# A change to a kernel

A Trainium2 kernel in Tile for eight cores. Each change is traced through the code before it is run; then its result is given, and at the end why.

## The inputs

From the reference program:

~~~python
kernel_name = 'mk_xattn_seq_d1_seqx_r2_40f633'
~~~

The reference program's inputs, by name, type and shape, before any split over the cores:

~~~text
x: bfloat16 [2, 2048, 640]
ctx_2048: bfloat16 [2, 154, 1024]
fside_S_0: bfloat16 [2048]
L0_xattn_W_q: bfloat16 [640, 640]
L0_xattn_W_k: bfloat16 [1024, 640]
L0_xattn_W_v: bfloat16 [1024, 640]
L0_xattn_W_k_ip: bfloat16 [1024, 640]
L0_xattn_W_v_ip: bfloat16 [1024, 640]
L0_xattn_W_out: bfloat16 [640, 640]
L0_xattn_b_out: bfloat16 [640]
~~~

## The kernel

This version passes the check below.

~~~python
from concourse import mybir
import concourse.bass as bass
from concourse.libnrt import PhysicalAddress, get_dma_mask_from_physical, logical_to_physical_core_id
F32 = mybir.dt.float32
BF = mybir.dt.bfloat16
AF = mybir.ActivationFunctionType
ALU = mybir.AluOpType
AX = mybir.AxisListType
ET = mybir.EngineType
EPS2 = 1e-24
LNS = 2.0 ** 20
SCALE = 32 ** -0.5
ZMIN, ZMAX = 1e-6, 1e15
FIRST = {2: (0, 1), 3: (1, 0)}
RNMAX = (EPS2 * LNS) ** -0.5
GROUPS = [list(range(8))]
QUARTER = ("core_b", "hbm")
def input_shard_spec():
    return {
        "x": ("core_a", QUARTER, None),
        "ctx_2048": ("core_a", None, None),
        "fside_S_0": (QUARTER,),
        "L0_xattn_W_k": (None, QUARTER),
        "L0_xattn_W_v": (None, QUARTER),
        "L0_xattn_W_k_ip": (None, QUARTER),
        "L0_xattn_W_v_ip": (None, QUARTER),
    }
def _phys(arm, rank):
    base = arm.logical - arm.logical % 8
    return logical_to_physical_core_id(base + rank, arm.node_id_4, trn_type="TRN2")
def kernel(tc, ins, outs):
    nc = tc.nc
    out = outs[0]
    x = ins["x"].rearrange("b s c -> (b s) c").rearrange("(p k) c -> p k c", k=4)
    ctx = ins["ctx_2048"].rearrange("b t e -> (b t) e")
    out_t = out.rearrange("b s c -> (b s) c").rearrange("(r p k) c -> p r k c", p=128, k=4)
    with (
        tc.sbuf_pool(name="const", bufs=1) as cp,
        tc.sbuf_pool(name="work", bufs=2) as wp,
        tc.sbuf_pool(name="prod", bufs=8) as ep,
        tc.sbuf_pool(name="exact", bufs=1) as fp,
        tc.psum_pool(name="psc", bufs=2) as psc,
        tc.psum_pool(name="pgm", bufs=2) as pgm,
        tc.psum_pool(name="pgl", bufs=1) as pgl,
        tc.psum_pool(name="pvz", bufs=1) as pvz,
        tc.psum_pool(name="pmi", bufs=1) as pmi,
        tc.manual_schedule(engines={ET.PE, ET.Activation, ET.DVE, ET.Pool, ET.SP}),
    ):
        def ct(shape, dt, name):
            return cp.tile(shape, dt, name=name)
        V, A, T, P = nc.vector, nc.scalar, nc.tensor, nc.gpsimd
        ctxm = ct([128, 1024], BF, "ctxm")
        ctxl = ct([26, 1024], BF, "ctxl")
        wk, wv, wki, wvi = (ct([128, 8, 160], BF, n) for n in ("wk", "wv", "wki", "wvi"))
        wq = ct([128, 5, 640], BF, "wq")
        wout = ct([128, 5, 640], BF, "wout")
        xs = ct([128, 4, 640], BF, "xs")
        mask = ct([128, 4], BF, "mask")
        nc.sync.dma_start(out=ctxm[:], in_=ctx[0:128, :])
        nc.scalar.dma_start(out=ctxl[:], in_=ctx[128:154, :])
        wkv = lambda n: ins["L0_xattn_W_" + n].rearrange("(p k) c -> p k c", k=8)
        wq_t = ins["L0_xattn_W_q"].rearrange("(p k) c -> p k c", k=5)
        nc.sync.dma_start(out=wk[:], in_=wkv("k"))
        nc.sync.dma_start(out=wv[:], in_=wkv("v"))
        nc.sync.dma_start(out=xs[:], in_=x)
        nc.sync.dma_start(out=wq[:, :, 0:256], in_=wq_t[:, :, 0:256])
        nc.sync.dma_start(out=wq[:, :, 256:384], in_=wq_t[:, :, 256:384])
        warm = ct([128, 512], BF, "warm")
        V.memset(warm[:], 0.0)
        ident = ct([128, 128], BF, "ident")
        P.memset(ident[:], 0.0)
        P.affine_select(out=ident[:], in_=ident[:], compare_op=ALU.not_equal, fill=1.0,
                        base=0, pattern=[[-1, 128]], channel_multiplier=1)
        ones = ct([128, 1], BF, "ones")
        kbd = ct([128, 5, 128], BF, "kbd")
        kip = ct([128, 5, 16], BF, "kip")
        vipt = ct([128, 480], BF, "vipt")
        gbd = ct([128, 128], BF, "gbd")
        bdv = ct([128, 5, 148], BF, "bdv")
        g2ml = ct([128, 32], BF, "g2ml")
        bdone = ct([128, 4], BF, "bdone")
        vmm = ct([128, 20, 37], BF, "vmm")
        V.memset(ones[:], 1.0)
        ipn = ct([128, 160], BF, "ipn")
        esel = ct([128, 8], BF, "esel")
        for n in range(2):
            V.tensor_tensor(esel[:, 4 * n:4 * n + 4], ident[:, 64 * n + 28:64 * n + 32], ident[:, 64 * n + 60:64 * n + 64], ALU.add)
        for t in (kbd, kip, vipt, gbd, g2ml, bdone):
            V.memset(t[:], 0.0)
        zsel = ct([128, 4], BF, "zsel")
        V.tensor_copy(zsel[:], ident[:, 22:128:32])
        for j in range(4):
            V.memset(bdone[32 * j:32 * j + 22, j:j + 1], 1.0)
            V.memset(gbd[32 * j:32 * j + 22, 32 * j + 22:32 * j + 23], 1.0)
        V.memset(g2ml[:, 22:23], 1.0)
        P.memset(bdv[:], 0.0)
        P.memset(vmm[:, :, 36:37], 1.0)
        for j in range(4):
            P.memset(bdv[32 * j:32 * j + 22, :, 37 * j + 36:37 * j + 37], 1.0)
        A.preload_act_table_set("natural_log_exp_and_others")
        one26 = ct([26, 128], BF, "one26")
        V.memset(one26[:], 1.0)
        sel = ct([22, 4, 32], BF, "sel")
        V.memset(sel[:], 0.0)
        V.tensor_copy(sel[:, :, 0:22], ident[0:22, 0:22].unsqueeze(1).to_broadcast([22, 4, 22]))
        junk = ct([26, 1024], BF, "junk")
        ssq = ct([26, 1], F32, "ssq")
        A.activation(junk[:], ctxl[:], AF.Square, accum_out=ssq[:])
        pw = psc.tile([128, 512], F32, name="sc")
        for _ in range(8):
            T.matmul(pw[:], lhsT=warm[:, 0:128], rhs=warm[:], start=True, stop=True)
        ctxT = ct([128, 8, 154], BF, "ctxT")
        ptm = [p.tile([128, 2, 128], BF, name=n) for p, n in ((psc, "sc"), (pgl, "gl"), (psc, "sc"), (pmi, "mi"))]
        ptl = pgm.tile([128, 8, 26], BF, name="gm")
        for k in range(8):
            T.transpose(ptl[:, k, :], ctxl[:, k::8], ident[0:26, 0:26])
        V.tensor_copy(ctxT[:, :, 128:154], ptl[:])
        for k in range(8):
            T.transpose(ptm[k // 2][:, k % 2, :], ctxm[:, k::8], ident[:])
            if k % 2:
                (A.copy if k % 4 == 3 else V.tensor_copy)(ctxT[:, k - 1:k + 1, 0:128], ptm[k // 2][:])
        kA = ct([128, 150], BF, "kA")
        kB = ct([32, 150], BF, "kB")
        vms = ct([128, 160], BF, "vms")
        vls = ct([22, 160], BF, "vls")
        V.tensor_scalar(ssq[:], ssq[:], EPS2, None, ALU.max)
        rip = ct([26, 1], F32, "rip")
        A.activation(rip[:], ssq[:], AF.Ln, scale=LNS)
        A.activation(rip[:], rip[:], AF.Exp, scale=-0.5)
        rsel = ct([26, 4], BF, "rsel")
        V.tensor_scalar(rsel[:], ident[0:26, 22:26], rip[:], LNS ** 0.5, ALU.mult, ALU.mult)
        pk = pvz.tile([128, 150], F32, name="vza")
        for k in range(8):
            T.matmul(pk[:], lhsT=wk[:, k, 0:128], rhs=ctxT[:, k, 0:150], start=k == 0, stop=k == 7)
        V.tensor_copy(kA[:], pk[:])
        pv = psc.tile([128, 160], F32, name="sc")
        for k in range(8):
            T.matmul(pv[:], lhsT=ctxT[:, k, 0:128], rhs=wv[:, k, :], start=k == 0, stop=k == 7)
        A.copy(vms[:], pv[:])
        p4 = pvz.tile([128, 160], F32, name="vzb")
        for k in range(8):
            for c0, w, lhsT, rhs in ((0, 22, ctxT[:, k, 128:150], wv[:, k, :]), (96, 32, wk[:, k, 128:160], ctxT[:, k, 0:150])):
                T.matmul(p4[c0:c0 + w, 0:rhs.shape[-1]], lhsT=lhsT, rhs=rhs, start=k == 0, stop=k == 7, skip_group_check=True,
                         tile_position=(0, c0))
        V.tensor_copy(vls[:], p4[0:22, :])
        A.copy(kB[:], p4[96:128, 0:150])
        pgx = pgm.tile([22, 26], F32, name="gm")
        for k in range(8):
            T.matmul(pgx[:], lhsT=ctxT[:, k, 128:150], rhs=ctxT[:, k, 128:154], start=k == 0, stop=k == 7)
        prip = pmi.tile([128, 4], F32, name="mi")
        T.matmul(prip[:], lhsT=one26[:], rhs=rsel[:], start=True, stop=True)
        pg = pgm.tile([128, 154], F32, name="gm")
        for k in range(8):
            T.matmul(pg[:], lhsT=ctxT[:, k, 0:128], rhs=ctxT[:, k, 0:154], start=k == 0, stop=k == 7)
        kT = ct([128, 5, 150], BF, "kT")
        kx = ct([128, 5, 8], BF, "kx")
        kxA = ct([128, 8], BF, "kxA")
        kxB = ct([32, 8], BF, "kxB")
        vm4 = ct([128, 640], BF, "vm4")
        vl4 = ct([22, 640], BF, "vl4")
        recv = [ct([128, 8, 640], BF, f"recv{i}") for i in range(4)]
        mine = [ct([128, 640], BF, f"mine{i}") for i in range(4)]
        with tc.collective(replica_groups=GROUPS, shared_outs=[kT[:], kx[:], vm4[:], vl4[:], *[r[:] for r in recv]], sems=14) as cc:
            def exchange(sem, pieces_of):
                for arm in tc.SwitchCoreId([ET.Pool]):
                    r = arm.logical % 8
                    b, q = r // 4, r % 4
                    me = _phys(arm, r)
                    taken = 0
                    transfers = []
                    for q2 in range(4):
                        to = _phys(arm, b * 4 + q2)
                        pa = PhysicalAddress.from_phys(to, node_id=arm.node_id_4)
                        free = get_dma_mask_from_physical(me, to) & ~taken
                        es = [e for e in range(16) if free >> e & 1][:4]
                        assert len(es) == 4
                        m = sum(1 << e for e in es)
                        taken |= m
                        pieces = [([src], [bass.Dst(ap, rid=pa.rid, pnc=pa.pnc, write_sem=sem.sem)]) for src, ap in pieces_of(q)]
                        transfers.append(bass.RemoteDMATransfer(dma_engine_mask=m, pieces=pieces))
                    cc.remote_dma_fused(transfers)
            def head(q, n, t):
                g, j = divmod(5 * q + n, 4)
                return t[32 * j:32 * j + 32, g, :]
            exchange(cc.sems[0], lambda q: [(vms[:], vm4[:, 160 * q:160 * q + 160]), (vls[:], vl4[:, 160 * q:160 * q + 160])]
                     + [(kA[32 * n:32 * n + 32, :] if n < 4 else kB[:], head(q, n, kT)) for n in range(5)])
            P.memset(wq[0:1, 0, 384:385], 0.0)
            nc.sync.dma_start(out=wq[:, :, 384:640], in_=wq_t[:, :, 384:640])
            nc.sync.dma_start(out=wki[:], in_=wkv("k_ip"))
            nc.sync.dma_start(out=wvi[:], in_=wkv("v_ip"))
            nc.sync.dma_start(out=mask[:], in_=ins["fside_S_0"].rearrange("(p k) -> p k", k=4))
            nc.sync.dma_start(out=wout[:], in_=ins["L0_xattn_W_out"].rearrange("(g p) c -> p g c", g=5))
            us = ct([81, 640], BF, "us")
            nc.sync.dma_start(out=us[80:81, :], in_=ins["L0_xattn_b_out"][:].unsqueeze(0))
            cc.wait_inc(cc.sems[0], 16, acquire=[kT[:], vm4[:], vl4[:]])
            xT = ct([128, 5, 512], BF, "xT")
            def xtr(k):
                pool, name = ((psc, "sc"), (psc, "sc"), (pvz, "vza"), (pvz, "vzb"), (pmi, "mi"))[k]
                pt = pool.tile([128, 512], BF, name=name)
                for st in range(4):
                    T.transpose(pt[:, st * 128:(st + 1) * 128], xs[:, st, k::5], ident[:])
                (V.tensor_copy if k % 2 == 0 else A.copy)(xT[:, k, :], pt[:])
            xtr(0)
            gls = ct([22, 26], BF, "gls")
            V.tensor_copy(gls[:], pgx[:])
            xtr(1)
            ripb = ct([128, 4], F32, "ripb")
            V.tensor_copy(ripb[:], prip[:])
            xtr(2)
            gmm = ct([128, 128], BF, "gmm")
            V.tensor_scalar(g2ml[:, 0:22], pg[:, 128:150], 2.0, None, ALU.mult)
            V.tensor_copy(gmm[:], pg[:, 0:128])
            V.tensor_tensor(vmm[:, :, 32:36], pg[:, 150:154].unsqueeze(1).to_broadcast([128, 20, 4]), ripb[:].unsqueeze(1).to_broadcast([128, 20, 4]), ALU.mult)
            xtr(3)
            pr = pgl.tile([128, 26], F32, name="gl")
            T.matmul(pr[:], lhsT=sel[:].rearrange("p a b -> p (a b)"), rhs=gls[:], start=True, stop=True)
            xtr(4)
            qT = ct([128, 5, 512], BF, "qT")
            def qproj(g):
                pq = (pgm if g in (0, 2) else pmi).tile([128, 512], F32, name="gm" if g in (0, 2) else "mi")
                for k in range(5):
                    T.matmul(pq[:], lhsT=wq[:, k, 128 * g:128 * g + 128], rhs=xT[:, k, :], start=k == 0, stop=k == 4)
                V.tensor_copy(qT[:, g, :], pq[:])
            qproj(0)
            for j in range(4):
                R = slice(32 * j, 32 * j + 32)
                P.tensor_copy(kbd[R, :, 32 * j:32 * j + 22], kT[R, :, 128:150])
            P.tensor_copy(vmm[:, :, 0:32], vm4[:].rearrange("p (h d) -> p h d", d=32))
            vlv = vl4[:].rearrange("p (g j d) -> p g j d", j=4, d=32)
            for j in range(4):
                R = slice(32 * j, 32 * j + 32)
                P.tensor_copy(bdv[32 * j:32 * j + 22, :, 37 * j:37 * j + 32], vlv[:, :, j, :])
            def ip_project():
                pn = pmi.tile([128, 160], F32, name="mi")
                for k in range(4):
                    for c in range(4):
                        kk = k + 4 * (c % 2)
                        T.matmul(pn[32 * c:32 * c + 32, :], lhsT=ctxT[:, kk, 122:154], rhs=(wvi if c > 1 else wki)[:, kk, :], start=k == 0,
                                 stop=k == 3, skip_group_check=True, tile_position=(0, 32 * c))
                V.tensor_copy(ipn[:], pn[:])
            def ip_exchange():
                pi = pgm.tile([128, 16], F32, name="gm")
                T.matmul(pi[:, 0:8], lhsT=ipn[:, 0:128], rhs=esel[:], start=True, stop=True, skip_group_check=True)
                T.matmul(pi[0:32, 8:16], lhsT=ipn[:, 128:160], rhs=esel[:], start=False, stop=True, skip_group_check=True)
                V.tensor_copy(kxA[:], pi[:, 0:8])
                V.tensor_copy(kxB[:], pi[0:32, 8:16])
                exchange(cc.sems[13], lambda q: [(kxA[32 * n:32 * n + 32, :] if n < 4 else kxB[:], head(q, n, kx)) for n in range(5)])
                cc.wait_inc(cc.sems[13], 16, acquire=[kx[:]])
                for j in range(4):
                    R = slice(32 * j, 32 * j + 32)
                    P.tensor_copy(kip[R, :, 4 * j:4 * j + 4], kx[R, :, 0:4])
                for j in range(4):
                    R = slice(32 * j, 32 * j + 32)
                    P.tensor_copy(vipt[R].rearrange("p (g c) -> p g c", c=96)[:, :, 4 * j:4 * j + 4], kx[R, :, 4:8])
            maskf = ct([128, 4], F32, "maskf")
            P.tensor_copy(maskf[:], mask[:])
            pipt = [ct([128, 81], BF, f"pip{n}") for n in range(2)]
            for t in pipt:
                P.memset(t[:, 80:81], 1.0)
            def build_us(hf):
                C = slice(320 * hf, 320 * hf + 320)
                pu = (psc if hf else pmi).tile([80, 320], F32, name="sc" if hf else "mi")
                for g in (0, 2, 4, 1, 3):
                    r0 = 32 * (g // 2)
                    r1 = min(r0 + 32, 80)
                    T.matmul(pu[r0:r1, :], lhsT=vipt[:, 80 * g + r0:80 * g + r1], rhs=wout[:, g, C], start=g % 2 == 0, stop=g % 2 == 1 or g == 4,
                             skip_group_check=True, tile_position=(0, r0))
                V.tensor_copy(us[0:80, C], pu[:])
            em = [ct([128, 4, 512], BF, f"em{g}") for g in range(5)]
            eL = ct([128, 5, 512], BF, "eL")
            pL = ct([128, 5, 512], BF, "pL")
            pd0 = [ct([128, 4, 128], BF, f"pd0_{g}") for g in range(5)]
            gb0 = {g: ct([128, 4, 128], BF, f"gb0_{g}") for g in (0, 2)}
            rows = lambda i: slice(128 * i, 128 * i + 128)
            flat = lambda t: t.rearrange("p a b -> p (a b)")
            st_ = [dict() for _ in range(4)]
            def scores(g):
                ts = [pool.tile([128, 512], F32, name=name) for pool, name in ((psc, "sc"), (psc, "sc"), (pvz, "vza"), (pvz, "vzb"))]
                for j, t in enumerate(ts):
                    R = slice(32 * j, 32 * j + 32)
                    T.matmul(t[:], lhsT=kT[R, g, 0:128], rhs=qT[R, g, :], start=True, stop=True)
                for j, t in enumerate(ts):
                    A.activation(em[g][:, j, :], t[:], AF.Exp, scale=SCALE)
            def scores_left(g):
                t = pgm.tile([128, 512], F32, name="gm")
                T.matmul(t[:], lhsT=kbd[:, g, :], rhs=qT[:, g, :], start=True, stop=True)
                A.activation(eL[:, g, :], t[:], AF.Exp, scale=SCALE)
            def gram_left(g):
                gl = pgl.tile([128, 512], F32, name="gl")
                for j in range(4):
                    T.matmul(gl[32 * j:32 * j + 32, :], lhsT=g2ml[:], rhs=em[g][:, j, :], start=True, stop=False, skip_group_check=True)
                T.matmul(gl[:], lhsT=gbd[:], rhs=eL[:, g, :], start=False, stop=True, skip_group_check=True)
                V.tensor_tensor(pL[:, g, :], gl[:], eL[:, g, :], ALU.mult)
            def vz_of(i, g):
                S = st_[i]
                return (S["vza"], g) if g < 3 else (S["vzb"], g - 3)
            def gram_main(i, g, later=False):
                e = em[g][:, :, rows(i)]
                gm = pgm.tile([128, 4, 128], F32, name="gm")
                T.matmul(gm[:], lhsT=gmm[:], rhs=e, start=True, stop=True)
                st_[i]["pd", g] = pd = pd0[g] if i == 0 else ep.tile([128, 4, 128], BF, name="pd")
                if g in (0, 2):
                    gb = gb0[g] if i == 0 else ep.tile([128, 4, 128], BF, name="gb")
                    A.copy(gb[:], gm[:])
                    mult = lambda: P.tensor_tensor(pd[:], gb[:], e, ALU.mult)
                else:
                    mult = lambda: V.tensor_tensor(pd[:], gm[:], e, ALU.mult)
                if later:
                    return mult
                mult()
            def values(i, g):
                S = st_[i]
                if g == 0 and "vza" not in S:
                    S["vza"] = pvz.tile([128, 492], F32, name="vza")
                if g == 3 and "vzb" not in S:
                    S["vzb"] = pvz.tile([128, 428], F32, name="vzb")
                vz, gg = vz_of(i, g)
                ao = 444 if g < 3 else 296
                v = vz[:, 148 * gg:148 * gg + 148]
                T.matmul(v, lhsT=eL[:, g, rows(i)], rhs=bdv[:, g, :], start=gg == 0, stop=False, skip_group_check=True)
                for j in range(4):
                    T.matmul(v[:, 37 * j:37 * j + 37], lhsT=em[g][:, j, rows(i)], rhs=vmm[:, 4 * g + j, :], start=False, stop=True, skip_group_check=True)
                T.matmul(vz[:, ao + 16 * gg:ao + 16 * gg + 16], lhsT=qT[:, g, rows(i)], rhs=kip[:, g, :], start=False, stop=True, skip_group_check=True)
            def s_main(i, g):
                S = st_[i]
                if g == 0:
                    S["S"] = psc.tile([128, 20], F32, name="sc")
                pd = S["pd", g]
                for j in range(4):
                    c = 4 * g + j
                    T.matmul(S["S"][:, c:c + 1], lhsT=pd[:, j, :], rhs=ones[:], start=c == 0, stop=False, skip_group_check=True)
            def s_left(i):
                for g in range(5):
                    T.matmul(st_[i]["S"][:, 4 * g:4 * g + 4], lhsT=pL[:, g, rows(i)], rhs=bdone[:], start=False, stop=True, skip_group_check=True)
            okb = ct([128, 80], BF, "okb")
            def zsums(zs, g):
                for i in range(4):
                    c = 16 * g + 4 * i
                    T.matmul(zs[:, c:c + 4], lhsT=pL[:, g, rows(i)], rhs=zsel[:], start=c == 0, stop=True, skip_group_check=True)
            def zcheck(zs, c0, c1):
                zc = zs[:, c0:c1]
                ok = ct([128, c1 - c0], F32, f"ok{c0}")
                V.tensor_scalar(ok[:], zc, ZMIN, None, ALU.is_ge)
                V.scalar_tensor_tensor(okb[:, c0:c1], zc, ZMAX, ok[:], ALU.is_le, ALU.mult)
            def zcount():
                pc = pmi.tile([1, 80], F32, name="mi")
                T.matmul(pc[:], lhsT=ones[:], rhs=okb[:], start=True, stop=True)
                cnt = ct([1, 1], mybir.dt.int32, "cnt")
                with nc.allow_low_precision(reason="whole numbers up to 10240"):
                    V.tensor_reduce(cnt[:], pc[:], axis=AX.X, op=ALU.add)
                return cnt
            def exact(cnt):
                n_ok = nc.values_load(cnt[:], engines=(ET.PE, ET.Activation, ET.DVE, ET.Pool))
                with tc.If(n_ok < 10240, preferred_fallthrough_block=True):
                    for g in range(5):
                        t = psc.tile([128, 512], F32, name="sc")
                        T.matmul(t[:], lhsT=kbd[:, g, :], rhs=qT[:, g, :], start=True, stop=True)
                        low = fp.tile([128, 512], F32, name="low")
                        V.tensor_copy(low[:], t[:])
                        for j in range(4):
                            R, RL = slice(32 * j, 32 * j + 32), slice(32 * j, 32 * j + 22)
                            t = psc.tile([128, 512], F32, name="sc")
                            T.matmul(t[:], lhsT=kT[R, g, 0:128], rhs=qT[R, g, :], start=True, stop=True)
                            raw, mxa, lft, mxl = (fp.tile([128, 512], F32, name=n) for n in ("raw", "mxa", "lft", "mxl"))
                            V.tensor_copy(raw[:], t[:])
                            P.memset(lft[:], -3e38)
                            P.tensor_copy(lft[0:22], low[RL])
                            P.partition_all_reduce(mxl[:], lft[:], 128, bass.bass_isa.ReduceOp.max)
                            P.partition_all_reduce(mxa[:], raw[:], 128, bass.bass_isa.ReduceOp.max)
                            V.tensor_tensor(mxa[:], mxa[:], mxl[:], ALU.max)
                            V.tensor_tensor(raw[:], raw[:], mxa[:], ALU.subtract)
                            V.tensor_tensor(low[RL], low[RL], mxa[RL], ALU.subtract)
                            A.activation(em[g][:, j, :], raw[:], AF.Exp, scale=SCALE)
                        A.activation(eL[:, g, :], low[:], AF.Exp, scale=SCALE)
                        gram_left(g)
                        gram_main(0, g, later=g == 2)
                        values(0, g)
                    run(norm(0, 0), norm(0, 1))
            def state(i):
                S = st_[i]
                for n, sh, dt in (("zr", [128, 20], F32), ("zr2", [128, 20], F32), ("sn", [128, 20, 4], F32), ("rn", [128, 20], F32),
                                  ("at", [128, 20, 32], BF), ("asb", [128, 20, 4], F32)):
                    S[n] = wp.tile(sh, dt, name=n)
            def norm(i, part):
                S = st_[i]
                vz, h0, nh = (S["vzb"], 12, 8) if part else (S["vza"], 0, 12)
                H = slice(h0, h0 + nh)
                t = vz[:, 0:37 * nh].rearrange("p (h c) -> p h c", c=37)
                zr = S["zr"]
                def over_z(dst, src, w):
                    V.tensor_tensor(dst, src, zr[:, H].unsqueeze(2).to_broadcast([128, nh, w]), ALU.mult)
                return [lambda: V.reciprocal(zr[:, H], t[:, :, 36]),
                        lambda: V.tensor_copy(S["asb"][:, H, :], vz[:, 37 * nh:41 * nh].rearrange("p (h n) -> p h n", n=4)),
                        lambda: V.tensor_tensor(S["zr2"][:, H], zr[:, H], zr[:, H], ALU.mult),
                        lambda: over_z(S["sn"][:, H, :], t[:, :, 32:36], 4),
                        lambda: over_z(S["at"][:, H, :], t[:, :, 0:32], 32)]
            def at_pool(i, part):
                S = st_[i]
                vz, h0, nh = (S["vzb"], 12, 8) if part else (S["vza"], 0, 12)
                H = slice(h0, h0 + nh)
                if not part:
                    S["vs"] = wp.tile([128, 20, 32], F32, name="vs")
                A.copy(S["vs"][:, H, :], vz[:, 0:37 * nh].rearrange("p (h c) -> p h c", c=37)[:, :, 0:32])
                S["atp", part] = lambda: P.tensor_tensor(S["at"][:, H, :], S["vs"][:, H, :], S["zr"][:, H].unsqueeze(2).to_broadcast([128, nh, 32]), ALU.mult)
            def norms(i):
                rn = st_[i]["rn"]
                V.scalar_tensor_tensor(rn[:], st_[i]["S"][:], 1e-30, st_[i]["zr2"][:], ALU.max, ALU.mult)
                A.activation(rn[:], rn[:], AF.Ln, scale=LNS)
                A.activation(rn[:], rn[:], AF.Exp, scale=-0.5)
            def fuse(i):
                S = st_[i]
                f = wp.tile([128, 20, 4], F32, name="f")
                mx = wp.tile([128, 20], F32, name="mx")
                S["pe"] = pe = wp.tile([128, 20, 4], F32, name="pe")
                def last():
                    V.tensor_tensor(f[:], f[:], mx[:].unsqueeze(2).to_broadcast([128, 20, 4]), ALU.subtract)
                    A.activation(pe[:], f[:], AF.Exp, scale=0.5 * LNS ** 0.5)
                return [lambda: V.scalar_tensor_tensor(f[:], S["rn"][:].unsqueeze(2).to_broadcast([128, 20, 4]), RNMAX, S["sn"][:], ALU.min, ALU.mult),
                        lambda: V.scalar_tensor_tensor(f[:], S["asb"][:], 2.0 * SCALE * LNS ** -0.5, f[:], ALU.mult, ALU.add),
                        lambda: V.tensor_reduce(mx[:], f[:], axis=AX.X, op=ALU.max),
                        last]
            def ip_probs(i):
                S = st_[i]
                sm = wp.tile([128, 20], F32, name="sm")
                pip = pipt[i % 2][:, 0:80].rearrange("p (h n) -> p h n", n=4)
                return [lambda: V.tensor_reduce(sm[:], S["pe"][:], axis=AX.X, op=ALU.add),
                        lambda: V.reciprocal(sm[:], sm[:]),
                        lambda: V.scalar_tensor_tensor(pip, S["pe"][:], maskf[:, i:i + 1], sm[:].unsqueeze(2).to_broadcast([128, 20, 4]), ALU.mult, ALU.mult)]
            def run(*lists):
                for k in range(max(map(len, lists))):
                    for ops in lists:
                        if k < len(ops):
                            ops[k]()
            def tr_at(i, g0=0, g1=5):
                S = st_[i]
                pt = psc.tile([128, 5, 128], BF, name="sc")
                atf = flat(S["at"][:])
                for g in range(g0, g1):
                    T.transpose(pt[:, g, :], atf[:, 128 * g:128 * g + 128], ident[:])
                if g0 == 0:
                    S["aT"] = wp.tile([128, 5, 128], BF, name="aT")
                A.copy(S["aT"][:, g0:g1, :], pt[:, g0:g1, :])
            def tr_ip(i):
                S = st_[i]
                pt = psc.tile([81, 128], BF, name="sc")
                T.transpose(pt[:], pipt[i % 2][:], ident[:])
                S["pT"] = pT = wp.tile([81, 128], BF, name="pT")
                A.copy(pT[:], pt[:])
            def direct(i):
                return i > 0
            def residual(i, hf):
                S = st_[i]
                if i == 3:
                    po = (pgm if hf else pvz).tile([128, 320], F32, name="gm" if hf else "vza")
                else:
                    po = (pgl if hf else pmi).tile([128, 320], F32, name="gl" if hf else "mi")
                S["po", hf] = po
                if direct(i):
                    T.matmul(po[:], lhsT=ident[:], rhs=xs[:, i, 320 * hf:320 * hf + 320], start=True, stop=False)
            def outproj(i, hf, g0=0, g1=5):
                S = st_[i]
                for g in range(g0, g1):
                    T.matmul(S["po", hf][:], lhsT=S["aT"][:, g, :], rhs=wout[:, g, 320 * hf:320 * hf + 320], start=g == 0 and not direct(i), stop=False)
            def outproj_ip(i, hf):
                S = st_[i]
                C = slice(320 * hf, 320 * hf + 320)
                po = S["po", hf]
                T.matmul(po[:], lhsT=S["pT"][:], rhs=us[:, C], start=False, stop=True)
                if direct(i):
                    (V.tensor_copy if (i, hf) in ((2, 1), (3, 0)) else A.copy)(mine[i][:, C], po[:])
                else:
                    tmp = wp.tile([128, 320], F32, name="tmp")
                    A.copy(tmp[:], po[:])
                    P.tensor_tensor(mine[i][:, C], tmp[:], xs[:, i, C], ALU.add)
            def send(*blocks):
                for arm in tc.SwitchCoreId([ET.Pool, ET.SP]):
                    r = arm.logical % 8
                    root = _phys(arm, 0)
                    masks = [get_dma_mask_from_physical(_phys(arm, q), root) for q in range(8)]
                    for i in blocks:
                        if i < 2:
                            parts = ((0, 640, 1 + 2 * i),)
                        else:
                            parts = tuple((320 * h, 320 * h + 320, 4 * i - 3 + 2 * n) for n, h in enumerate(FIRST[i]))
                        if r == 0:
                            nc.sync.dma_start(out=out_t[:, 0, i, :], in_=mine[i][:])
                            for c0, c1, n in parts:
                                for far, (q0, q1) in enumerate(((1, 4), (4, 8))):
                                    arrivals = sum(bin(m).count("1") for m in masks[q0:q1])
                                    got = recv[i][:, q0:q1, c0:c1]
                                    cc.wait_inc(cc.sems[n + far], arrivals, acquire=[got])
                                    nc.sync.dma_start(out=out_t[:, q0:q1, i, c0:c1], in_=got)
                        else:
                            pa = PhysicalAddress.from_phys(root, node_id=arm.node_id_4)
                            for c0, c1, n in parts:
                                cc.remote_dma(recv[i][:, r, c0:c1], mine[i][:, c0:c1], remote_sem=cc.sems[n + (r >= 4)], pid=pa.pnc,
                                              routing_id=pa.rid, dma_engine_mask=masks[r])
            def keep_busy(n):
                pw = psc.tile([128, 512], F32, name="sc")
                for _ in range(n):
                    T.matmul(pw[:], lhsT=warm[:, 0:128], rhs=warm[:], start=True, stop=True)
            qproj(1)
            for j in range(4):
                R = slice(32 * j, 32 * j + 32)
                V.tensor_copy(gbd[R, 32 * j:32 * j + 22], pr[R, 0:22])
            for j in range(4):
                R = slice(32 * j, 32 * j + 32)
                V.tensor_tensor(bdv[R, :, 37 * j + 32:37 * j + 36], pr[R, 22:26].unsqueeze(1).to_broadcast([32, 5, 4]), ripb[R].unsqueeze(1).to_broadcast([32, 5, 4]), ALU.mult)
            for g in range(5):
                scores(g)
                if 0 < g < 4:
                    gram_left(g - 1)
                scores_left(g)
                if g == 4:
                    gram_left(3)
                if g < 3:
                    qproj(g + 2)
                if g == 0:
                    ip_project()
                elif g == 1:
                    ip_exchange()
                elif g == 3:
                    build_us(0)
            build_us(1)
            state(0)
            gram_left(4)
            gram_main(0, 0)
            gram_main(0, 1)
            values(0, 0)
            zs = psc.tile([128, 80], F32, name="sc")
            for g in range(5):
                zsums(zs, g)
            zcheck(zs, 0, 80)
            gram_main(0, 3)
            values(0, 1)
            cnt = zcount()
            gram_main(0, 4)
            values(0, 2)
            gram_2 = gram_main(0, 2, later=True)
            values(0, 3)
            values(0, 4)
            exact(cnt)
            run(norm(0, 0))
            run(norm(0, 1))
            gram_2()
            gram_main(1, 0)
            for g in (0, 1, 3):
                s_main(0, g)
            values(1, 0)
            values(1, 1)
            s_main(0, 2)
            for i in range(1, 4):
                p = i - 1
                state(i)
                s_main(p, 4)
                s_left(p)
                norms(p)
                gram_main(i, 1)
                values(i, 2)
                tr_at(p)
                gram_main(i, 2)
                run(fuse(p), norm(i, 0)[:4])
                gram_main(i, 3)
                values(i, 3)
                residual(p, 0)
                if i == 3:
                    break
                outproj(p, 0)
                run(ip_probs(p), norm(i, 0)[4:])
                gram_main(i, 4)
                values(i, 4)
                residual(p, 1)
                outproj(p, 1)
                s_main(i, 0)
                s_main(i, 1)
                values(i + 1, 0)
                tr_ip(p)
                gram_main(i + 1, 0)
                values(i + 1, 1)
                s_main(i, 2)
                s_main(i, 3)
                run(norm(i, 1))
                outproj_ip(p, 0)
                outproj_ip(p, 1)
                send(p)
            at_pool(3, 0)
            st_[3]["atp", 0]()
            outproj(2, 0, 0, 3)
            gram_main(3, 4)
            outproj(2, 0, 3, 5)
            values(3, 4)
            for g in range(5):
                s_main(3, g)
            s_left(3)
            zr, asb, zr2, sn = norm(3, 1)[:4]
            sm, rsm, pip = ip_probs(2)
            run([sm, zr, rsm, zr2, asb])
            at_pool(3, 1)
            st_[3]["atp", 1]()
            norms(3)
            run([pip, sn])
            residual(2, 1)
            outproj(2, 1, 0, 4)
            tr_ip(2)
            outproj(2, 1, 4, 5)
            tr_at(3, 0, 3)
            outproj_ip(2, 0)
            run(fuse(3))
            outproj_ip(2, 1)
            residual(3, 1)
            tr_at(3, 3, 5)
            outproj(3, 1)
            residual(3, 0)
            run(ip_probs(3))
            outproj(3, 0, 0, 3)
            tr_ip(3)
            outproj(3, 0, 3, 4)
            outproj_ip(3, 1)
            outproj(3, 0, 4, 5)
            outproj_ip(3, 0)
            send(2, 3)
~~~

## The check

Each version is built for the chip and then run in the instruction-level simulator with its race detector on. The run must end, and the outputs must be finite and agree with the reference within bounds. A version can fail by a data race, a semaphore race, a deadlock, NaN or inf, wrong values, a read of memory that it has not written, or a refusal by the build. The simulator fills memory that was never written with NaN and refuses most reads of bytes that still belong to an earlier tile. Tile gives a tile its slot at its first write; tiles of one tag take their slots in the order in which the code first writes them, while other ready work may be reordered; a deadlock over slots is found when the kernel is built. The race detector takes semaphore waits and drains, with what follows from them, as order. Queue order serves between TensorE's matmuls and transposes, except in the row-tile case below; on another engine it does not order a compute instruction's write after an earlier compute instruction's read, whatever the distance. It also counts as data races, when nothing orders them, two engines on one PSUM bank and 32-partition quadrant, reads included; two matmuls from different row tiles of one tiling mode into one bank and quadrant; and two Pool instructions in which different Q7 cores both read or both write the same 16 partitions, the cores being counted from each operand's start partition. A wait on an engine's compute instruction covers its earlier compute instructions. Most reads of SBUF or PSUM bytes last written under another tensor's name are refused, padding included.

## Change 1, to the kernel above

~~~diff
--- before.py
+++ after.py
@@ -149,9 +149,6 @@
             T.matmul(pgx[:], lhsT=ctxT[:, k, 128:150], rhs=ctxT[:, k, 128:154], start=k == 0, stop=k == 7)
         prip = pmi.tile([128, 4], F32, name="mi")
         T.matmul(prip[:], lhsT=one26[:], rhs=rsel[:], start=True, stop=True)
-        pg = pgm.tile([128, 154], F32, name="gm")
-        for k in range(8):
-            T.matmul(pg[:], lhsT=ctxT[:, k, 0:128], rhs=ctxT[:, k, 0:154], start=k == 0, stop=k == 7)
         kT = ct([128, 5, 150], BF, "kT")
         kx = ct([128, 5, 8], BF, "kx")
         kxA = ct([128, 8], BF, "kxA")
@@ -207,10 +204,6 @@
             ripb = ct([128, 4], F32, "ripb")
             V.tensor_copy(ripb[:], prip[:])
             xtr(2)
-            gmm = ct([128, 128], BF, "gmm")
-            V.tensor_scalar(g2ml[:, 0:22], pg[:, 128:150], 2.0, None, ALU.mult)
-            V.tensor_copy(gmm[:], pg[:, 0:128])
-            V.tensor_tensor(vmm[:, :, 32:36], pg[:, 150:154].unsqueeze(1).to_broadcast([128, 20, 4]), ripb[:].unsqueeze(1).to_broadcast([128, 20, 4]), ALU.mult)
             xtr(3)
             pr = pgl.tile([128, 26], F32, name="gl")
             T.matmul(pr[:], lhsT=sel[:].rearrange("p a b -> p (a b)"), rhs=gls[:], start=True, stop=True)
@@ -222,6 +215,13 @@
                     T.matmul(pq[:], lhsT=wq[:, k, 128 * g:128 * g + 128], rhs=xT[:, k, :], start=k == 0, stop=k == 4)
                 V.tensor_copy(qT[:, g, :], pq[:])
             qproj(0)
+            pg = pgm.tile([128, 154], F32, name="gm")
+            for k in range(8):
+                T.matmul(pg[:], lhsT=ctxT[:, k, 0:128], rhs=ctxT[:, k, 0:154], start=k == 0, stop=k == 7)
+            gmm = ct([128, 128], BF, "gmm")
+            V.tensor_scalar(g2ml[:, 0:22], pg[:, 128:150], 2.0, None, ALU.mult)
+            V.tensor_copy(gmm[:], pg[:, 0:128])
+            V.tensor_tensor(vmm[:, :, 32:36], pg[:, 150:154].unsqueeze(1).to_broadcast([128, 20, 4]), ripb[:].unsqueeze(1).to_broadcast([128, 20, 4]), ALU.mult)
             for j in range(4):
                 R = slice(32 * j, 32 * j + 32)
                 P.tensor_copy(kbd[R, :, 32 * j:32 * j + 22], kT[R, :, 128:150])
@@ -270,7 +270,7 @@
             eL = ct([128, 5, 512], BF, "eL")
             pL = ct([128, 5, 512], BF, "pL")
             pd0 = [ct([128, 4, 128], BF, f"pd0_{g}") for g in range(5)]
-            gb0 = {g: ct([128, 4, 128], BF, f"gb0_{g}") for g in (0, 2)}
+            gb0 = {g: ct([128, 4, 128], BF, f"gb0_{g}") for g in (0, 1, 2)}
             rows = lambda i: slice(128 * i, 128 * i + 128)
             flat = lambda t: t.rearrange("p a b -> p (a b)")
             st_ = [dict() for _ in range(4)]
@@ -299,7 +299,7 @@
                 gm = pgm.tile([128, 4, 128], F32, name="gm")
                 T.matmul(gm[:], lhsT=gmm[:], rhs=e, start=True, stop=True)
                 st_[i]["pd", g] = pd = pd0[g] if i == 0 else ep.tile([128, 4, 128], BF, name="pd")
-                if g in (0, 2):
+                if g in (0, 2) or (i, g) == (0, 1):
                     gb = gb0[g] if i == 0 else ep.tile([128, 4, 128], BF, name="gb")
                     A.copy(gb[:], gm[:])
                     mult = lambda: P.tensor_tensor(pd[:], gb[:], e, ALU.mult)
@@ -499,25 +499,26 @@
                 pw = psc.tile([128, 512], F32, name="sc")
                 for _ in range(n):
                     T.matmul(pw[:], lhsT=warm[:, 0:128], rhs=warm[:], start=True, stop=True)
-            qproj(1)
-            for j in range(4):
-                R = slice(32 * j, 32 * j + 32)
-                V.tensor_copy(gbd[R, 32 * j:32 * j + 22], pr[R, 0:22])
-            for j in range(4):
-                R = slice(32 * j, 32 * j + 32)
-                V.tensor_tensor(bdv[R, :, 37 * j + 32:37 * j + 36], pr[R, 22:26].unsqueeze(1).to_broadcast([32, 5, 4]), ripb[R].unsqueeze(1).to_broadcast([32, 5, 4]), ALU.mult)
             for g in range(5):
                 scores(g)
+                if g == 1:
+                    ip_project()
                 if 0 < g < 4:
                     gram_left(g - 1)
                 scores_left(g)
                 if g == 4:
                     gram_left(3)
+                if g == 0:
+                    qproj(1)
+                for j in range(4):
+                    R = slice(32 * j, 32 * j + 32)
+                    V.tensor_copy(gbd[R, 32 * j:32 * j + 22], pr[R, 0:22])
+                for j in range(4):
+                    R = slice(32 * j, 32 * j + 32)
+                    V.tensor_tensor(bdv[R, :, 37 * j + 32:37 * j + 36], pr[R, 22:26].unsqueeze(1).to_broadcast([32, 5, 4]), ripb[R].unsqueeze(1).to_broadcast([32, 5, 4]), ALU.mult)
                 if g < 3:
                     qproj(g + 2)
-                if g == 0:
-                    ip_project()
-                elif g == 1:
+                if g == 1:
                     ip_exchange()
                 elif g == 3:
                     build_us(0)
@@ -530,11 +531,11 @@
             zs = psc.tile([128, 80], F32, name="sc")
             for g in range(5):
                 zsums(zs, g)
+            gram_main(0, 3)
             zcheck(zs, 0, 80)
-            gram_main(0, 3)
             values(0, 1)
+            gram_main(0, 4)
             cnt = zcount()
-            gram_main(0, 4)
             values(0, 2)
             gram_2 = gram_main(0, 2, later=True)
             values(0, 3)
~~~

### Trace

1. The diff, hunk by hunk.
 - Hunk 1 removes the eight `pg` matmuls (pool `pgm`, tag "gm") that followed `prip`.
 - Hunk 2 removes the three groups that read `pg` (`gmm`, `g2ml[:, 0:22]`, `vmm[:, :, 32:36]`) between `xtr(2)` and `xtr(3)`.
 - Hunk 3 puts `pg` and its readers back after `qproj(0)`.
 - Hunk 4 adds the key 1 to `gb0`, one [128, 4, 128] bf16 tile, 1024 bytes per partition.
 - Hunk 5 sends (i, g) == (0, 1) of `gram_main` through `A.copy` to `gb` and a Pool multiply.
 - Hunk 6 takes `qproj(1)` and the `pr` readers (writers of `gbd` and `bdv[..., 37j+32:37j+36]`) from before the score loop and puts them inside it, and moves `ip_project()` to g == 1, before `gram_left(0)`. Tags touched: "mi", and "gl" through `pr`.
 - Hunk 7 swaps `gram_main(0, 3)` with `zcheck`, and `gram_main(0, 4)` with `zcount`.

2. `pg` and the tag "gm", which has two slots. First writes were ptl, pgx, pg, qproj(0); now they are ptl (slot 0), pgx (slot 1), qproj(0) (slot 0), pg (slot 1). Does pg wait on a later instruction? It needs pgx to be free, whose only reader is `V.tensor_copy(gls[:], pgx[:])`, earlier in program order than pg. `qproj(0)` needs ptl free, whose reader was the `ctxT` copy far above. pg is read by DVE directly after its matmuls. The next user of slot 0 is `scores_left(0)`, which needs the qT copy of `qproj(0)`; slot 1 then goes to `qproj(2)`, after the three readers of pg. No wait runs backwards.

3. Who writes what the moved readers need? `ripb` is copied from `prip` between `xtr(1)` and `xtr(2)`, so it stands before the new place of the `vmm` write. `gmm` is first used in `gram_main(0, 0)`, after the loop. `g2ml` is first used in `gram_left(0)`. `vmm` columns 32:36 come from DVE and columns 0:32 from Pool, disjoint bytes; all are read first in `values(0, 0)`. These are in order.

4. `gb0[1]` is read under its own name after `A.copy(gb[:], gm[:])`; the Pool multiply has SBUF operands only (`gb`, `e`, `pd`), so no PSUM operand reaches GpSimd, which the Trainium skill's PSUM page forbids. SBUF grows by 1 KiB; the large tiles listed sum to roughly 190 KB per partition of about 208 KiB, so space is not near.

5. `ip_project` at g == 1, tag "mi" with one slot: after `xtr(4)` come `qproj(1)` (g = 0), then `pn` (g = 1), then `qproj(3)` (g = 1), then `build_us(0)` (g = 3). Each is copied out by DVE directly after its matmuls, and `ipn` is written before `ip_exchange()` reads it. `qT[:, 1, :]` is written at g = 0, before `scores(1)`. Closed.

6. Now the indentation of the moved `pr` readers. The lines read:
 `                if g == 0:`
 `                    qproj(1)`
 `                for j in range(4):`
 `                    R = slice(32 * j, 32 * j + 32)`
 `                    V.tensor_copy(gbd[R, 32 * j:32 * j + 22], pr[R, 0:22])`
 The `for j` stands at the level of `if g == 0:`, so it is in the body of `for g in range(5)` and not under the condition. The eight DVE instructions are issued in all five trips, forty reads of `pr` in place of eight. The values are the same each time, so repetition by itself would not alter a number.

7. Which slot does `pr` hold? `pr = pgl.tile([128, 26], F32, name="gl")`, with `tc.psum_pool(name="pgl", bufs=1)`. One slot, one PSUM bank. The other users of that tag are one of the `ptm` tiles, earlier, and `gl` in `gram_left`, later. So the question is whether every read of `pr` comes before the first write of the first `gl`.

8. The trips by hand.
 - g = 0: `scores(0)`, no `gram_left`, `scores_left(0)`, `qproj(1)`, eight reads of `pr`, `qproj(2)`. Harmless.
 - g = 1: `scores(1)`, `ip_project()`, then `gram_left(0)`. Its first matmul writes `gl[0:32, :]` and asks for the one "gl" slot. After it in the code come `scores_left(1)`, then eight more reads of `pr`.
 - g = 2, 3: `gram_left(1)`, `gram_left(2)`, each followed by eight reads of `pr`.
 - g = 4: `gram_left(3)` and then the last eight reads.
 In the old code all reads of `pr` stood before the loop, hence before `gram_left(0)`.

9. Does the slot pass to `gl` after the g = 0 reads? A tile's release depends on all its accessors, and the accessors of `pr` include the g = 4 DVE instructions. So the matmul of `gram_left(0)` waits for the last `bdv` write of trip 4. That DVE instruction stands in the DVE stream behind `V.tensor_tensor(pL[:, g, :], gl[:], eL[:, g, :], ALU.mult)` of `gram_left(0)`, which needs those same matmuls.

10. Could other ready work be moved ahead so the cycle opens? The kernel is under `tc.manual_schedule(engines={ET.PE, ET.Activation, ET.DVE, ET.Pool, ET.SP})`, which names DVE and PE, so the streams appear to follow the written order; the scheduler's handling of that call is not printed. Even with free reordering there is a data cycle. The `gbd` writes of trips 1 to 4 overwrite what `T.matmul(gl[:], lhsT=gbd[:], ...)` of `gram_left(0)` reads, so they must come after that matmul, which must come after the release of `pr`, which must come after those writes. No order satisfies this.

11. Could it show otherwise? If the slot were handed over regardless, the trip 1 reads of `pr` would touch bytes owned by `gl`, a read of another tile's data. By the release rule the cycle stands first, and it is found when the kernel is built, before any simulated instruction.

12. Hunk 7, briefly. `gram_main(0, 3)` takes a "gm" slot and multiplies on DVE before `zcheck`; `zs` is held in "sc" meanwhile, and no new "sc" tile is written before `zcheck` in the printed lines. `zcount` uses "mi" after `gram_main(0, 4)`, which uses "gm". Nothing crosses.

13. Weighing. The certain fault is the unconditional re-read of `pr` after `gram_left(0)` claims the only "gl" slot. It does not depend on timing and is met at build. The expected result is a slot deadlock; a stale-tile read is the less likely face of the same fault.

Verdict before the run: it deadlocks (chance of passing: 3 in 100).

### Result

The version deadlocked.

~~~text
concourse.bass_interp.DeadlockException: Deadlock detected!
Tile gl_984 (needed by I-985, InstMatmult from kernel.py::291) is waiting for a slot of tag 'gl' (without tag= or offset=, a tile's tag is its name) of pool 'pgl' (bufs=1); all of that tag's slots are held by gl_857.
If the tiles on a line above must be live at the same time, raise bufs= for their tag or give some of them another tag.
Core 0, ins I-986, InstMatmult from kernel.py::291 deadlocked waiting for instruction I-985, InstMatmult from kernel.py::291 to start in instruction I-986
Core 0, ins I-987, InstMatmult from kernel.py::291 deadlocked waiting for instruction I-985, InstMatmult from kernel.py::291 to start in instruction I-987
Core 0, ins I-989, InstMatmult from kernel.py::292 deadlocked waiting for instruction I-987, InstMatmult from kernel.py::291 to start in instruction I-989
Core 0, ins I-989, InstMatmult from kernel.py::292 deadlocked waiting for instruction I-986, InstMatmult from kernel.py::291 to start in instruction I-989
Core 0, ins I-989, InstMatmult from kernel.py::292 deadlocked waiting for instruction I-985, InstMatmult from kernels/tile_own_9
~~~

## Trying a fix

Steps 6 to 9 found it. In the message, `gl_857` is `pr`, `gl_984` is the `gl` of `gram_left(0)`, and I-985 to I-987 are its line-291 matmuls, I-989 its line-292 `gbd` matmul. The text is cut there. Both reader loops belong under `if g == 0:`.

~~~diff
--- before.py
+++ after.py
@@ -511,10 +511,10 @@
                 if g == 0:
                     qproj(1)
-                for j in range(4):
-                    R = slice(32 * j, 32 * j + 32)
-                    V.tensor_copy(gbd[R, 32 * j:32 * j + 22], pr[R, 0:22])
-                for j in range(4):
-                    R = slice(32 * j, 32 * j + 32)
-                    V.tensor_tensor(bdv[R, :, 37 * j + 32:37 * j + 36], pr[R, 22:26].unsqueeze(1).to_broadcast([32, 5, 4]), ripb[R].unsqueeze(1).to_broadcast([32, 5, 4]), ALU.mult)
+                    for j in range(4):
+                        R = slice(32 * j, 32 * j + 32)
+                        V.tensor_copy(gbd[R, 32 * j:32 * j + 22], pr[R, 0:22])
+                    for j in range(4):
+                        R = slice(32 * j, 32 * j + 32)
+                        V.tensor_tensor(bdv[R, :, 37 * j + 32:37 * j + 36], pr[R, 22:26].unsqueeze(1).to_broadcast([32, 5, 4]), ripb[R].unsqueeze(1).to_broadcast([32, 5, 4]), ALU.mult)
                 if g < 3:
                     qproj(g + 2)
~~~

With eight reads of `pr` in trip 0 only, its last reader precedes `gram_left(0)` in trip 1, so the single "gl" slot is free, and `gbd` is complete before its first use. The patch adds no tile. The remaining risk is a fault that the deadlock hid, in the moved `pg`, in `ip_project()` or in the Pool multiply through `gb0[1]`. Their "gm" and "mi" slots are each released by earlier readers, so a pass is expected. Chance of passing: 91 in 100.

The patched version passed the check.

The run confirms that with the reads of `pr` only in trip 0 the deadlock is gone, and the check finds no second fault behind it; the patched version was not run on a chip. The patch cures the fault. It gives up no part of the intended change, and no other place needs mending. The moved `pg`, the later `ip_project()`, the route through `gb0[1]` and the swaps passed together; no run tested one alone.

## Why change 1 failed

The deciding rule is Tile's: a tile is released only after all its accessors, and the pool `pgl` has one slot for the tag "gl". The release rule comes from Tile, the slot count from `bufs=1`. Before the change both loops that read `pr` stood once, ahead of `for g in range(5)`, so every read preceded the first `gl`. Under `if g == 0:` they precede it again, which removes the cycle itself and not merely the report.

On a chip. The build stops while the instructions are being ordered, so no program exists and nothing reaches a chip.

The trace in hindsight. Steps 6 and 8 to 10 reached the real cause: step 6 reads the indentation, step 9 finds the wait and step 10 shows that reordering cannot open it.

Step 7 is false in "The other users of that tag are one of the `ptm` tiles, earlier, and `gl` in `gram_left`, later": `residual(i, 1)` for i < 3 also takes `pgl` "gl". It comes after the cycle and changes nothing.

Step 5 is false in "then `qproj(3)` (g = 1), then `build_us(0)` (g = 3)": `qproj(4)` takes "mi" at g = 2 between them, and its DVE copy frees the slot.

The result settles step 11's alternative: the slot was not handed over. Step 10's unprinted scheduler handling did not matter. The patched version keeps the moves of steps 2, 5 and 12.

To carry over. When one-time accesses of a tile move into a loop, check by indentation how many trips issue them, and that none of them must wait, through data or queue order, for the tile that next takes its slot.
